# A change to a kernel

A Trainium2 kernel in raw Bass. Each change is traced through the code before it is run; then its result is given, and at the end why.

## The inputs

The reference program's inputs, by name, type and shape:

~~~text
x: float32 [8, 256, 256]
ctx_2048: float32 [8, 256, 512]
itok_Bx1_68_817: int32 [8, 1]
mask_BxS2_fk1: float32 [8, 256]
mask_BxS2_ik0: int32 [8, 256]
mask_BxS2_if0: int32 [8, 256]
L0_attn_wq_w: float32 [256, 256]
L0_attn_wk_w: float32 [256, 256]
L0_attn_wv_w: float32 [256, 256]
L0_attn_q_norm_w: float32 [256]
L0_attn_k_norm_w: float32 [256]
L0_attn_alpha_w: float32 [1, 16384]
L0_attn_theta_w: float32 [1, 16384]
L0_attn_eta_w: float32 [1, 16384]
L0_attn_mem_w0: float32 [512, 256]
L0_attn_mem_w1: float32 [256, 512]
L0_attn_mem_ln_w: float32 [256]
L0_xattn_W_src: float32 [512, 512]
L0_xattn_b_src: float32 [512]
L0_xattn_W_tgt: float32 [256, 256]
L0_xattn_b_tgt: float32 [256]
L0_xattn_W_out: float32 [256, 512]
L0_xattn_b_out: float32 [256]
L0_ffn_Wg: float32 [8, 256, 256]
L0_ffn_Wu: float32 [8, 256, 256]
L0_ffn_Wd: float32 [8, 256, 256]
L0_ffn_Wr: float32 [256, 8]
L0_ffn_temperature: float32 [1]
L1_attn_W_toP: float32 [256, 128]
L1_attn_W_U: float32 [256, 128, 4]
L1_attn_W_F: float32 [256, 128]
L1_attn_W_V: float32 [128, 4]
L1_attn_W_lam: float32 [128, 64]
L1_attn_B_mat: float32 [128, 64]
L1_attn_C_mat: float32 [64, 128]
L1_attn_W_fromP: float32 [128, 256]
L1_xattn_b: float32 [256]
L1_ffn_router_w: float32 [32, 256]
L1_ffn_router_bias: float32 [32]
L1_ffn_gate_w: float32 [32, 128, 256]
L1_ffn_up_w: float32 [32, 128, 256]
L1_ffn_down_w: float32 [32, 256, 128]
L1_ffn_sgate_w: float32 [512, 256]
L1_ffn_sup_w: float32 [512, 256]
L1_ffn_sdown_w: float32 [256, 512]
L2_attn_Wq: float32 [256, 256]
L2_attn_Wk: float32 [256, 256]
L2_attn_Wv: float32 [256, 256]
L2_attn_Wo: float32 [256, 256]
L2_attn_ln_w: float32 [256]
L2_attn_ln_b: float32 [256]
L2_xattn_b: float32 [1]
L2_ffn_w_gate: int32 [768, 256]
L2_ffn_w_up: int32 [768, 256]
L2_ffn_w_down: int32 [256, 768]
L3_attn_Wq: float32 [256, 256]
L3_attn_bq: float32 [256]
L3_attn_Wk: float32 [256, 256]
L3_attn_bk: float32 [256]
L3_attn_Wv: float32 [256, 256]
L3_attn_bv: float32 [256]
L3_attn_Wo: float32 [256, 256]
L3_attn_bo: float32 [256]
L3_attn_Wq_lsr: float32 [16, 16, 32]
L3_attn_Wk_lsr: float32 [16, 16, 32]
L3_xattn_W_in: float32 [256, 256]
L3_xattn_b_in: float32 [256]
L3_xattn_g_res: float32 [256]
L3_xattn_g_init: float32 [512]
L3_ffn_w1: float32 [256, 1024]
L3_ffn_b1: float32 [1024]
L3_ffn_w2: float32 [1024, 256]
L3_ffn_b2: float32 [256]
~~~

## The kernel

This version passes the check below. Parts that the changes do not touch are left out, as marked.

~~~python
import math
from contextlib import ExitStack
from itertools import chain
import numpy as np
import concourse.bass as bass
# ... lines 6 to 11 stand in the diff
P = 128
B, S, D = 8, 256, 256
N = B * S
NT = N // P
NG = 4
GT = N // NG
NEG = -1.0e30
PHASES = tuple(range(12))
MISC = [("ident", 128), ("ones", 128), ("half0", 128), ("half1", 128), ("tri", 128), ("iota", 256),
        ("pcol", 2), ("m16", 8), ("m32", 4), ("evo", 512), ("causal", 256), ("mhalf", 16), ("onesrow", 256)]
WCOLS = {
    0: [("wq", 512), ("wk", 512), ("wv", 512), ("gw", 768), ("qn", 256), ("kn", 256)],
    1: [("wsrc", 2048), ("wtgt", 512), ("wout", 1024), ("bk", 2), ("bt", 2), ("bv", 256), ("bo", 256)],
    2: [("wr", 16), ("temp", 1)],
    3: [("wp", 256), ("wu", 1024), ("wf", 256), ("wv", 4), ("wlam", 64), ("bm", 64), ("cm", 128), ("wfrom", 256)],
    4: [("b", 256)],
    5: [("rw", 64), ("rb", 32), ("sg", 1024), ("su", 1024), ("sd", 1024)],
# ... lines 29 to 31 left out
    9: [("wq", 512), ("wk", 512), ("wv", 512), ("wo", 512), ("bq", 2), ("bk", 2), ("bv", 256), ("bo", 256),
        ("lq", 256), ("lk", 256)],
    10: [("win", 512), ("bin", 256), ("gres", 256), ("ginit", 256), ("lt", 512)],
    11: [("w1", 2048), ("w2", 2048), ("b1", 8), ("b2", 256)],
}
STATE = [("w0T", 1024), ("w1", 1024), ("w1T", 1024), ("ln", 256)]
def total(cols):
    return sum(c for _, c in cols)
class Engine:
    def __init__(self, sem):
        self.sem, self.n, self.items, self.seen = sem, 0, [], {}
    def wait(self, *after):
        for t in after:
            if t is None:
                continue
            if isinstance(t, list):
# ... lines 48 to 50 left out
            if self.seen.get(sem.name, 0) < v:
                self.seen[sem.name] = v
                self.items.append((None, sem, v))
    def __call__(self, fn, *after, inc=True):
        self.wait(*after)
        if inc:
            self.n += 1
        self.items.append((fn, self.sem if inc else None, 1))
        return (self.sem, self.n) if inc else None
    def now(self):
        return (self.sem, self.n) if self.n else None
    def play(self, eng):
        for fn, sem, v in self.items:
            if fn is None:
                eng.wait_ge(sem, v)
            else:
                ins = fn(eng)
                if sem is not None:
# ... lines 69 to 72 left out
class Slot:
    def __init__(self, ap):
        self.ap, self.free, self.done = ap, None, None
class Ring:
    def __init__(self, aps):
        self.slots, self.i = [a if isinstance(a, Slot) else Slot(a) for a in aps], 0
    def take(self):
        s = self.slots[self.i % len(self.slots)]
        self.i += 1
        return s
def program(nc, a, out):
    with ExitStack() as ctx:
# ... lines 85 to 88 left out
        V, A, G, T, SP = (Engine(sem(n)) for n in ("s_dve", "s_act", "s_pool", "s_pe", "s_sp"))
        banks = [Slot(ctx.enter_context(nc.psum_tensor(f"ps{i}", [P, 512], F32))[:, :]) for i in range(8)]
        X = sb("X", NT * D)[:, :].rearrange("p (t d) -> p t d", d=D)
        XN = sb("XN", NT * D)[:, :].rearrange("p (t d) -> p t d", d=D)
        XT = sb("XT", 2 * N)[:, :].rearrange("p (k n) -> p k n", k=2)
# ... lines 94 to 96 left out
        SML = sb("SML", 1024)
        SCRN = 14848
        SCR = sb("SCR", SCRN)
# ... lines 100 to 105 left out
        C = carve(CST, MISC)
        ident, ones = C["ident"], C["ones"]
        def scratch(start=0):
            at = [start]
            def get(cols):
                at[0] += cols
                assert at[0] <= SCRN, at[0]
                return SCR[:, at[0] - cols:at[0]]
            return get
        f_x, f_c = [Flow(sem(f"f_x{g}")) for g in range(NG)], Flow(sem("f_c"))
# ... lines 116 to 119 left out
        def dma(flow, dst, src, *after):
            flow.n += 16
            SP.wait(*after)
            SP.items.append((lambda e: e.dma_start(dst, src), flow.sem, 16))
            return (flow.sem, flow.n)
        def mm(ps, lhsT, rhs, start, stop, *after, inc=False):
            return T(lambda e: e.matmul(ps, lhsT, rhs, start=start, stop=stop), *after, inc=inc)
        def group(ps, pairs, *after, inc=True):
            for i, (l, r) in enumerate(pairs):
                t = mm(ps, l, r, i == 0, i == len(pairs) - 1, *(after if i == 0 else ()),
                       inc=inc and i == len(pairs) - 1)
            return t
        def tr(ps, src, *after, inc=False):
            return T(lambda e: e.transpose(ps, src, ident), *after, inc=inc)
        def tt(q, o, i0, i1, op, *after):
            return q(lambda e: e.tensor_tensor(o, i0, i1, op), *after)
        def ts(q, o, i0, s1, s2, op0, op1, *after):
            if op1 is None:
                return q(lambda e: e.tensor_scalar(o, i0, s1, None, op0), *after)
            return q(lambda e: e.tensor_scalar(o, i0, s1, s2, op0, op1), *after)
        def stt(o, i0, s, i1, op0, op1, *after):
            return V(lambda e: e.scalar_tensor_tensor(o, i0, s, i1, op0, op1), *after)
# ... lines 142 to 144 left out
        def act(o, i, f, *after, bias=0.0, scale=1.0, acc=None):
            if acc is None:
                return A(lambda e: e.activation(o, i, f, bias=bias, scale=scale), *after)
            return A(lambda e: e.activation(o, i, f, bias=bias, scale=scale, accum_out=acc), *after)
        def cp(q, o, i, *after):
            if q is A:
                return A(lambda e: e.activation(o, i, ACT.Copy), *after)
            return q(lambda e: e.tensor_copy(o, i), *after)
        def red(o, i, op, *after, absolute=False):
            if absolute:
                return V(lambda e: e.tensor_reduce(o, i, AX.X, op, apply_absolute_value=True), *after)
            return V(lambda e: e.tensor_reduce(o, i, AX.X, op), *after)
# ... lines 157 to 189 left out
        sml = SML[:, 160:1024]
# ... lines 191 to 195 left out
        class Norm:
            def __init__(self, turn):
                self.tx, self.tn, self.turn, self.age, self.rs = [None] * NG, [None] * NT, turn, {}, {}
            def ready(self, g, *after):
                self.age[g] = 0
                self.rs[g] = stats(X, 4 * g, 1e-5, V.now(), *after)
            def scale(self, g):
# ... lines 203 to 220 left out
        class Store:
            def ready(self, g, *after):
                dma(f_o, out[:, 4 * g:4 * g + 4, :], X[:, 4 * g:4 * g + 4, :], *after)
            def scale(self, g):
                pass
            tick = lambda self: None
        ring_now, now, nxt = [None], [None], [None]
# ... lines 228 to 243 left out
        def turn_tiles(src, g, ring, *after):
            done = []
# ... lines 246 to 252 left out
        def tok(t):
            return slice(t * P, (t + 1) * P)
        def psum(*which):
            return Ring([banks[i] for i in which])
        def l0_attn(w, tw):
            R = psum(*range(8))
            tx, tn = begin(R)
# ... lines 260 to 265 left out
            w1 = st["w1"].rearrange("p (k n) -> p k n", k=2)
# ... lines 267 to 357 left out
            R, RG, RF = psum(6, 7), psum(0, 1, 2, 3, 4), psum(5)
            first = keys(0, RG)
# ... lines 360 to 406 left out
            for c in range(4):
# ... lines 408 to 491 left out
                b1, b0 = [], []
# ... lines 493 to 527 left out
                got = []
# ... lines 529 to 568 left out
            for g in range(NG):
# ... lines 570 to 580 left out
                pairs = []
# ... lines 582 to 605 left out
        def attend(get, nh, dk, dh, prep, q_of, k_of, v_of, mask_of, qscale, scale, post, causal=False):
            RS, RT, RO = psum(0, 1), psum(2, 3), psum(4, 5)
            QM = Ring([get(256) for _ in range(4)])
            SM = Ring([get(512).rearrange("p (q k) -> p q k", q=2) for _ in range(4)])
            PB = Ring([get(512).rearrange("p (q k) -> p q k", q=2) for _ in range(4)])
            PT = Ring([get(512).rearrange("p (k q) -> p k q", k=2) for _ in range(3)])
            MX = Ring([sml[:, 4 * i:4 * i + 4] for i in range(6)])
            RW = Ring([sml[:, 32 + 32 * i:32 + 32 * i + 2 * nh] for i in range(2)])
            RC = Ring([sml[:, 96 + 32 * i:96 + 32 * i + 2 * nh] for i in range(2)])
            items = [(b, h) for b in range(B) for h in range(nh)]
# ... lines 616 to 621 left out
            def finish(g):
                for _ in g:
                    pass
            def mask_q(b, h):
                if h == 0:
                    finish(preps[b])
                src, tq = q_of(b, h)
                d = QM.take()
                qm[(b, h)] = (d, ts(G, d.ap, src, hm[:, h % per:h % per + 1], qscale, ALU.mult, ALU.mult, d.free, tq))
            def scores(b, h):
# ... lines 632 to 636 left out
                for q in range(2):
                    t = mm(s.ap[:, q * 256:q * 256 + kn[q]], d.ap[:, tok(q)], kk[:, 0:kn[q]], True, True, s.free, tq, tk,
                           inc=q == 1)
                d.free = t
                m, sm, rw = MX.take(), SM.take(), rowsum[b]
                src = s.ap.rearrange("p (q k) -> p q k", q=2)
# ... lines 643 to 654 left out
            def turn(b, h):
# ... lines 656 to 658 left out
                last = [(k, q) for k in range(2) for q in range(2) if k * P < kn[q]]
                for k, q in last:
                    t = tr(r.ap[:, k * 256 + q * P:k * 256 + (q + 1) * P], pb.ap[:, q, tok(k)], r.free, u,
                           inc=(k, q) == last[-1])
# ... lines 663 to 671 left out
            def value(b, h):
# ... lines 673 to 679 left out
                first, end = h * dh % 32 == 0, (h + 1) * dh % 32 == 0
# ... lines 681 to 683 left out
                for i, (k, q0) in enumerate(steps):
                    t = mm(dst[:, q0:256], va[k], pt.ap[:, k, q0:256], first and i == 0, end and i == 1, o.free, u, tv,
                           inc=i == 1)
# ... lines 687 to 734 left out
        def project(OB, OT, R, fr):
            r = R.take()
            for k in range(2):
                for q in range(2):
                    t = tr(r.ap[:, k * 256 + q * P:k * 256 + (q + 1) * P], OB[:, q, tok(k)], r.free, fr["scaled"],
                           inc=k + q == 2)
# ... lines 741 to 744 left out
        def l0_xattn(w, tw):
            R = psum(6, 7)
            get = scratch()
            tx, tn = begin(R)
# ... lines 749 to 805 left out
            def post(b, o, rc, t, v):
# ... lines 807 to 814 left out
                ub = tt(G, xx, xx, rows(w["bo"], 2), ALU.add, tn[2 * b + 1], tw)
# ... lines 816 to 826 left out
        def ctx_attention(w, tw, nh):
            R = psum(6, 7)
            get = scratch()
            tx, tn = begin(R)
# ... lines 831 to 841 left out
            else:
                mi = get(2048).bitcast(I32)
                t_i = dma(f_d[0], mi, a["ik0_row"])
                u = cp(V, amask, mi, t_i)
                u = ts(V, amask, amask, -NEG, NEG, ALU.mult, ALU.add, u)
                t_am = ts(V, amask, amask, w["b"], None, ALU.add, None, u, tw)
            KB, VB = (by_two(get, 2, 512, 2) for _ in range(2))
            if nh == 16:
                VM = Ring([get(1024).rearrange("p (e k s) -> p e k s", e=2, k=2) for _ in range(2)])
            OB, OTs = (get(512).rearrange("p (k s) -> p k s", k=2) for _ in range(2))
# ... lines 852 to 859 left out
            dh = 256 // nh
            def prep(b):
                k, v, tl = ld[b]
                if nh == 16:
# ... lines 864 to 872 left out
            def q_of(b, h):
                return XT[:, h * dh // P, b * 256:(b + 1) * 256], tx[b // 2]
            def k_of(b, h):
                return cur[b][0].ap[:, h * dh // P, :], cur[b][2]
            def v_of(b, h):
                c = 32 * (h * dh // 32)
                v = cur[b][1].ap
                return [(v[:, h % 2, k, c:c + 32] if nh == 16 else v[:, k, c:c + 32]) for k in range(2)], cur[b][3]
            def post(b, o, rc, t, v):
                for s in cur[b][0:2]:
                    s.free = t
                if b + 2 < B:
                    load(b + 2)
                yield
                yield from unturn(o, rc, nh, OTs, OB, R, fr, t, v)
                xx = X[:, 2 * b:2 * b + 2, :]
                fr["ob"] = tt(G, xx, xx, OB, ALU.add, fr["scaled"], tn[2 * b + 1])
                ended.append((b, fr["ob"]))
                if nh == 8 and 8 in PHASES and 2 <= b:
# ... lines 892 to 898 stand in the diff
            SB = Ring([get(512) for _ in range(2)])
# ... lines 900 to 928 stand in the diff
                    for i in range(2):
                        t = group(r.ap[:, i * 256:(i + 1) * 256],
                                  [(hb.ap[:, m, (2 * h + i) * P:(2 * h + i + 1) * P], wd(m)) for m in range(nh)],
                                  r.free, th)
                    if col is None:
                        i0 = 4 * g + 2 * h
                        xx = X[:, i0:i0 + 2, :].rearrange("p t d -> p (t d)")
                        r.free = tt(V, xx, xx, r.ap, ALU.add, t, last_x[i0], last_x[i0 + 1])
                        last_x[i0] = last_x[i0 + 1] = r.free
                    else:
                        for i in range(2):
                            i0 = 4 * g + 2 * h + i
# ... lines 941 to 960 stand in the diff
            return dma(flow, RING[:, s0 * 768:(s0 + per) * 768], a[name][:, n, :], *after)
        l0e = {}
        def load_l0_experts(which, *after):
            if 2 in PHASES:
                for n in which:
                    l0e[n] = ring_expert("l0e", n, 2, *after)
        l1e = {}
        def load_l1_experts(*after):
            if 5 in PHASES:
                for n in range(16):
                    l1e[n] = ring_expert("l1e", n, 1, *after)
        def top_mask(vals, n, k, mask, *after):
            m8 = sml[:, 600:728].rearrange("p (t e) -> p t e", e=8)
# ... lines 974 to 982 left out
            return ts(V, mask, mask, -2.0, None, ALU.is_equal, None, u2)
        def l0_ffn(w, tw):
            R = psum(4, 5, 6, 7)
            get = scratch()
            tx, tn = begin(R)
            wr = w["wr"].rearrange("p (k n) -> p k n", k=2)
            it = sml[:, 0:1]
            z, inh, ds, zn, wt = (get(128) for _ in range(5))
            three = lambda x: x.rearrange("p (t e) -> p t e", e=8)
            fbp = get(16 * 14).rearrange("p (t e) -> p t e", e=14)
            msk = get(16 * 14).rearrange("p (t e) -> p t e", e=14)
            weight = []
            def route():
                u0 = V(lambda e: e.reciprocal(it, w["temp"]), tw)
                um = V(lambda e: e.memset(fbp[:, :, 8:14], -1.0))
                for g in range(NG):
                    tx[g]
                b = R.take()
                for t_ in range(NT):
                    t = group(b.ap[:, 8 * t_:8 * t_ + 8], [(XT[:, k, tok(t_)], wr[:, k, :]) for k in range(2)],
                              b.free, tx[t_ // 4], tw)
                b.free = u = ts(V, z, b.ap[:, 0:128], it, None, ALU.mult, None, t, u0)
                yield
                us = act(inh, z, ACT.Sigmoid, u)
                lo = 0.5 - math.log(4.0 / 3.0)
                u = ts(V, ds, inh, -1.0 / math.e, None, ALU.add, None, us)
                u = act(ds, ds, ACT.Abs, u)
                ue = act(wt, ds, ACT.Exp, u, scale=-1.0 / 0.1)
                uf = act(fbp[:, :, 0:8], three(ds), ACT.Exp, u, scale=-1.0 / 0.3)
                yield
                u = ts(V, zn, inh, float(np.float32(lo)), None, ALU.is_ge, None, us)
                u = stt(zn, inh, 0.5, zn, ALU.is_le, ALU.mult, u)
                uw = tt(V, wt, wt, zn, ALU.mult, u, ue)
                um = yield from top_mask(fbp, 8, 2, msk, uf, um)
                u = tt(V, three(ds), fbp[:, :, 0:8], msk[:, :, 0:8], ALU.mult, um)
                yield
                c1, c2, c3 = sml[:, 16:32], sml[:, 32:48], sml[:, 48:64]
                u = red(c1, three(ds), ALU.add, u)
                u = ts(V, c1, c1, 1e-8, None, ALU.max, None, u)
                u = V(lambda e: e.reciprocal(c1, c1), u)
                u = tt(V, three(ds), three(ds), bc(c1, 8), ALU.mult, u)
                u1 = red(c2, three(wt), ALU.add, uw)
                u1 = ts(V, c3, c2, 1e-8, None, ALU.is_lt, None, u1)
                yield
                u2 = ts(V, c2, c3, -1.0, 1.0, ALU.mult, ALU.add, u1)
                u = tt(V, three(ds), three(ds), bc(c3, 8), ALU.mult, u, u1)
                u2 = tt(V, three(wt), three(wt), bc(c2, 8), ALU.mult, u2)
                u = tt(V, wt, wt, ds, ALU.add, u, u2)
                yield
                u = red(c1, three(wt), ALU.add, u)
                u = ts(V, c1, c1, 1e-8, None, ALU.max, None, u)
# ... lines 1034 to 1047 stand in the diff
            tx, tn = begin(R)
            wp = w["wp"].rearrange("p (k n) -> p k n", k=2)
            wu = w["wu"].rearrange("p (k a n) -> p k a n", k=2, a=4)
            wf = w["wf"].rearrange("p (k n) -> p k n", k=2)
            tT, lam, ui, sT = get(2048), get(2048), get(2048), get(2048)
            FG = Ring([get(512) for _ in range(2)])
            TT = Ring([get(512) for _ in range(2)])
            cuts = [slice(g * GT, (g + 1) * GT) for g in range(NG)]
            tlam, tu = [], []
            for g in range(NG):
                xs = [XT[:, k, cuts[g]] for k in range(2)]
                b = R.take()
                t = group(b.ap, [(wp[:, k, :], xs[k]) for k in range(2)], b.free, tx[g], tw)
                b.free = u = cp(V, tT[:, cuts[g]], b.ap, t)
                for i in range(4):
                    b = R.take()
                    t = group(b.ap, [(wu[:, k, i, :], xs[k]) for k in range(2)], b.free)
                    b.free = u = stt(tT[:, cuts[g]], b.ap, w["wv"][:, i:i + 1], tT[:, cuts[g]], ALU.mult, ALU.add, t, u)
                b = R.take()
                t = group(b.ap, [(wf[:, k, :], xs[k]) for k in range(2)], b.free)
# ... lines 1068 to 1070 left out
                f.free = t = mm(b.ap[0:64, :], w["wlam"], f.ap, True, True, v, b.free, inc=True)
                b.free = v = act(lam[0:64, cuts[g]], b.ap[0:64, :], ACT.Sigmoid, t)
                b = R.take()
                t = mm(b.ap[0:64, :], w["bm"], tT[:, cuts[g]], True, True, u, b.free, inc=True)
                b.free = u2 = cp(A, ui[0:64, cuts[g]], b.ap[0:64, :], t)
# ... lines 1076 to 1080 left out
                t = mm(b.ap, w["cm"][0:64, :], sT[0:64, cuts[g]], True, True, us, b.free, inc=True)
                q = TT.take()
                b.free = u = tt(V, q.ap, tT[:, cuts[g]], b.ap, ALU.add, t, q.free)
                for h in range(2):
                    b = R.take()
                    for i in range(2):
                        t = mm(b.ap[:, i * 256:(i + 1) * 256], q.ap[:, tok(2 * h + i)], w["wfrom"], True, True, u,
                               b.free, inc=True)
                    xx = X[:, 4 * g + 2 * h:4 * g + 2 * h + 2, :].rearrange("p t d -> p (t d)")
                    b.free = u = tt(V, xx, xx, b.ap, ALU.add, t, tn[4 * g + 3])
# ... lines 1091 to 1093 left out
        def l1_ffn(w, tw):
            R = psum(4, 5, 6, 7)
            get = scratch()
            tx, tn = begin(R)
            rw = w["rw"].rearrange("p (k n) -> p k n", k=2)
            sc = get(16 * 36).rearrange("p (t e) -> p t e", e=36)
            msk = get(16 * 36).rearrange("p (t e) -> p t e", e=36)
            lg = get(512).rearrange("p (t e) -> p t e", e=32)
            c1 = sml[:, 16:32]
            weight = []
            def route():
                yield
                for g in range(NG):
                    tx[g]
                b = R.take()
                for t_ in range(NT):
                    t = group(b.ap[:, 32 * t_:32 * t_ + 32], [(XT[:, k, tok(t_)], rw[:, k, :]) for k in range(2)],
                              b.free, tx[t_ // 4], tw)
                um = V(lambda e: e.memset(sc[:, :, 32:36], -1.0))
                b.free = u = tt(V, lg, b.ap.rearrange("p (t e) -> p t e", e=32), rows(w["rb"], 16), ALU.add, t)
                u1 = red(c1, lg, ALU.max, u)
                yield
                u = tt(V, lg, lg, bc(c1, 32), ALU.subtract, u1)
                u = act(lg, lg, ACT.Exp, u)
                yield
                u1 = red(c1, lg, ALU.add, u)
                u1 = V(lambda e: e.reciprocal(c1, c1), u1)
                u = tt(V, sc[:, :, 0:32], lg, bc(c1, 32), ALU.mult, u1)
                um = yield from top_mask(sc, 32, 4, msk, u, um)
                u = tt(V, lg, sc[:, :, 0:32], msk[:, :, 0:32], ALU.mult, um)
                yield
                u = red(c1, lg, ALU.add, u)
                u = ts(V, c1, c1, 1e-12, None, ALU.max, None, u)
                u = V(lambda e: e.reciprocal(c1, c1), u)
                weight.append(tt(V, lg, lg, bc(c1, 32), ALU.mult, u))
# ... lines 1129 to 1149 stand in the diff
        def quantise(dst, src, nb, kind, work, *after):
            top, floor, bits = kind
            big, small = work
            am, s, r = (small.ap[:, i * nb:(i + 1) * nb] for i in range(3))
            y, m = (big.ap[:, i * 1024:i * 1024 + nb * 128].rearrange("p (b n) -> p b n", b=nb) for i in range(2))
            u = red(am, src, ALU.max, small.free, *after, absolute=True)
            u = ts(V, s, am, 1.0 / top, None, ALU.mult, None, u)
            u = V(lambda e: e.reciprocal(r, s), u)
            yield
            for i in range(nb):
                u1 = act(y[:, i, :], src[:, i, :], ACT.Copy, u, big.free, scale=r[:, i:i + 1])
            yield
            u = ts(V, m.bitcast(I32), y.bitcast(I32), 0x7F800000, None, ALU.bitwise_and, None, u1, big.free)
            u = ts(V, m, m, floor, 1.5 * 2.0 ** (23 - bits), ALU.max, ALU.mult, u)
            yield
            u = tt(G, y, y, m, ALU.add, u)
            u = tt(G, y, y, m, ALU.subtract, u)
            yield
            for i in range(nb):
                u1 = act(dst[:, i, :], y[:, i, :], ACT.Copy, u, scale=s[:, i:i + 1])
# ... lines 1170 to 1172 left out
        def quantise_weights(work):
            for n in ("wq", "wk", "wv", "wo"):
                w4 = W[6][n].rearrange("p (b n) -> p b n", n=128)
                w6[n] = yield from quantise(w4, w4, 4, E4, work, w_tok[6])
                yield
        def l2_attn(w, tw):
            R = RG = psum(*range(8))
            get = scratch()
            _, tn = begin(RG)
            sm = [Slot(sml[:, 24 * i:24 * i + 24]) for i in range(6)]
            work = [(Slot(get(2048) if i < 5 else RING[:, 10240:12288]), sm[i]) for i in range(6)]
            wT = RING[:, 8192:10240].rearrange("p (i k n) -> p i k n", i=4, k=2)
            sets = [Slot(x) for x in (RING[:, 0:4096], RING[:, 4096:8192], WA[1][:, 64:4160], get(4096))]
            if not w6:
                for _ in quantise_weights(work[0]):
                    pass
            tws, tx = [], {}
            for i, n in enumerate(("wq", "wk", "wv", "wo")):
                w3 = w[n].rearrange("p (o n) -> p o n", o=2)
                b = RG.take()
                for k in range(2):
                    for o in range(2):
                        t = tr(b.ap[:, k * 256 + o * P:k * 256 + (o + 1) * P], w3[:, o, tok(k)], b.free, w6[n],
                               inc=k + o == 2)
# ... lines 1197 to 1216 left out
            def batch(b_, i):
# ... lines 1218 to 1244 left out
                blk = parts["qk"].rearrange("p (b n) -> p b n", n=128)
# ... lines 1246 to 1248 left out
                for c in range(2):
                    b = R.take()
                    for k in range(2):
                        for q in range(2):
                            t = tr(b.ap[:, k * 256 + q * P:k * 256 + (q + 1) * P], QK[:, q, c, tok(k)], b.free, u,
                                   inc=k + q == 2)
# ... lines 1255 to 1271 left out
                for k in range(2):
                    for q in range(2):
                        t = tr(b.ap[:, k * 256 + q * P:k * 256 + (q + 1) * P], PB[:, q, tok(k)], b.free, u2,
                               inc=k + q == 2)
# ... lines 1276 to 1287 left out
                u = yield from quantise(ob, ob, 4, E4, wk, u)
                yield
                b = R.take()
                for k in range(2):
                    for q in range(2):
                        t = tr(b.ap[:, k * 256 + q * P:k * 256 + (q + 1) * P], OB[:, q, tok(k)], b.free, u,
                               inc=k + q == 2)
                b.free = u = cp(A, parts["ot"], b.ap, t, st.free)
                yield
                b = R.take()
                for q in range(2):
                    t = group(b.ap[:, q * 256:(q + 1) * 256], [(OT[:, k, tok(q)], wT[:, 3, k, :]) for k in range(2)],
# ... lines 1300 to 1307 left out
            while b_ < B or running:
                for chain in groups:
                    if chain and next(chain[0], "end") == "end":
                        chain.pop(0)
                for g in running[:]:
                    if next(g, "end") == "end":
                        running.remove(g)
                tick()
                if b_ < B and len(running) < 4 and b_ // 2 in tx:
                    running.append(batch(b_, b_ % 4))
                    b_ += 1
        l2w = {}
        def dequantise(n, parts):
            c = 4608 // parts
            l2w[0] = ts(G, RING[:, n * c:(n + 1) * c], W[8]["wi"].bitcast(I32)[:, n * c:(n + 1) * c],
                        float(np.float32(1.0 / 127.0)), None, ALU.mult, None, w_tok[8])
        def l2_ffn(w, tw):
            R = psum(*range(8))
            get = scratch()
            tx, tn = begin(R)
            if not l2w:
                dequantise(0, 1)
            wf = RING[:, 0:4608]
# ... lines 1331 to 1338 stand in the diff
            tx, tn = begin(R)
            w3 = {n: w[n].rearrange("p (k n) -> p k n", k=2) for n in ("wq", "wk", "wv", "wo")}
            lsr = {"wq": w["lq"].rearrange("p (k n) -> p k n", k=2), "wk": w["lk"].rearrange("p (k n) -> p k n", k=2)}
            F = by_two(get, 2, 512, 2)
            QB, KB = (Ring([RING[:, o + 1024 * i:o + 1024 * (i + 1)].rearrange("p (m s) -> p m s", m=4) for i in range(2)])
                      for o in (8192, 10240))
            VM = Ring([get(1024).rearrange("p (e k s) -> p e k s", e=2, k=2) for _ in range(2)])
            VB = by_two(get, 1, 512, 2)
            junk = Ring([get(512)])
            OB, OT, OTs = (get(512).rearrange("p (k s) -> p k s", k=2) for _ in range(3))
            evo = C["evo"].rearrange("p (e s) -> p e s", e=2)
            cur, fr = {}, {}
            def prep(b):
                tx[b // 2]
                sl = slice(b * 256, (b + 1) * 256)
                slots, tqk = [], []
                for n, bias, ring in (("wq", "bq", QB), ("wk", "bk", KB)):
                    f, dst = F.take(), ring.take()
                    r = R.take()
                    for m in range(2):
                        t = group(r.ap[:, m * 256:(m + 1) * 256], [(w3[n][:, k, tok(m)], XT[:, k, sl]) for k in range(2)],
                                  r.free, tx[b // 2], tw)
                    for m in range(2):
                        u = ts(V, f.ap[:, m, :], r.ap[:, m * 256:(m + 1) * 256], w[bias][:, m:m + 1], None, ALU.add,
# ... lines 1363 to 1365 left out
                    got = []
                    for hh in range(2):
                        r = R.take()
                        for i in range(2):
                            m = 2 * i + hh
                            o = 64 * hh
                            t = mm(r.ap[:, i * 256:(i + 1) * 256], lsr[n][o:o + 64, m // 2, :], f.ap[o:o + 64, m // 2, :],
                                   True, True, u, r.free, inc=True)
                        r.free = v = evac(dst.ap.rearrange("p (i e) s -> p e i s", e=2)[:, hh, :, :],
                                          r.ap.rearrange("p (i s) -> p i s", i=2), t, dst.free)
                        got.append(v)
                        yield
                    f.free = t
                    slots.append(dst)
                    tqk.append(got)
                vm, v = VM.take(), VB.take()
                r = R.take()
                for m in range(2):
                    t = group(r.ap[:, m * 256:(m + 1) * 256],
                              [(XT[:, i, tok(2 * b + m)], w3["wv"][:, i, :]) for i in range(2)], r.free)
# ... lines 1386 to 1396 left out
            def post(b, o, rc, t, v):
# ... lines 1398 to 1405 left out
                ub = tt(G, xx, xx, rows(w["bo"], 2), ALU.add, tn[2 * b + 1], tw)
# ... lines 1407 to 1428 left out
        def l3_xattn(w, tw):
# ... lines 1430 to 1433 left out
            tx, tn = begin(R)
# ... lines 1435 to 1460 left out
            tx, held = {}, {}
            def residual(g):
# ... lines 1463 to 1466 left out
                for i in range(4 * g, 4 * g + 4):
                    ub = tt(G, X[:, i, :], X[:, i, :], w["bin"], ALU.add, tn[i], tw)
# ... lines 1469 to 1473 left out
            def marks(b_):
# ... lines 1475 to 1483 left out
                oh.free = t = group(b.ap[:, 0:256], [(ones, oh.ap[:, h, :]) for h in range(2)], b.free, v)
                b.free = v = ts(V, cn.ap, b.ap[:, 0:256], 1.0, None, ALU.min, None, t, cn.free)
                cn.free = v = V(lambda e: e.tensor_tensor_scan(pl.ap, onesrow, cn.ap, -1.0, ALU.mult, ALU.add), v, pl.free)
                b = R.take()
                for h in range(2):
                    t = group(b.ap[:, h * 256:(h + 1) * 256],
                              [(lt[:, i, tok(h)], CX[:, 2 * b_ + i, 0:256]) for i in range(2)], b.free, uc, tw)
                b.free = v3 = cp(A, dp.ap.rearrange("p h d -> p (h d)"), b.ap, t, dp.free)
                v = ts(V, pl.ap, pl.ap, 0.0, 255.0, ALU.max, ALU.min, v)
                for h in range(2):
                    pl.free = v = ts(V, sel.ap[:, h, :], pl.ap, C["pcol"][:, h:h + 1], None, ALU.is_equal, None, v, sel.free)
                held[b_] = (sel, dp, v, v3)
            def add(b_):
                sel, dp, v, v3 = held.pop(b_)
                t_x, ub = tx[b_ // 2]
                b = R.take()
                for h in range(2):
                    t = group(b.ap[:, h * 256:(h + 1) * 256],
                              [(sel.ap[:, i, tok(h)], dp.ap[:, i, :]) for i in range(2)]
                              + [(XT[:, k, tok(2 * b_ + h)], win[:, k, :]) for k in range(2)], b.free, v, v3, t_x)
                sel.free = dp.free = t
                xx = X[:, 2 * b_:2 * b_ + 2, :].rearrange("p t d -> p (t d)")
                b.free = v = tt(V, xx, xx, b.ap, ALU.add, t, ub)
                if b_ % 2:
                    final(b_ // 2, v)
            rs = chain(*(residual(g) for g in range(NG)))
            ms = {b_: marks(b_) for b_ in range(B)}
            for s in range(2):
                next(ms[s])
                next(rs)
            for b_ in range(B):
                for _ in ms[b_]:
                    pass
                for _ in range(2):
                    next(rs, None)
                if b_ + 2 < B:
                    next(ms[b_ + 2])
                add(b_)
                tick()
        def l3_ffn(w, tw):
            R = psum(*range(8))
            get = scratch()
            tx, tn = begin(R)
            w1 = w["w1"].rearrange("p (k n) -> p k n", k=2)
# ... lines 1528 to 1535 stand in the diff
            q.wait(t_c)
        nhalf, onesrow = sml[:, 863:864], C["onesrow"]
        t_half = V(lambda e: e.memset(nhalf, 0.5))
        layers = [l0_attn, l0_xattn, l0_ffn, l1_attn, ctx_attention, l1_ffn, l2_attn, ctx_attention, l2_ffn, l3_attn,
                  l3_xattn, l3_ffn]
        load_weights(PHASES[0])
        nxt[0] = Norm(PHASES[0] not in (6, 10))
        ring_now[0] = psum(*range(8))
        for g in range(NG):
            nxt[0].ready(g, t_x[g])
            if g:
                nxt[0][g - 1]
        nxt[0].scale(NG - 1)
        barrier_tok[0] = t_x
        for n, p in enumerate(PHASES):
            t = barrier_tok[0]
            now[0] = nxt[0]
            nxt[0] = Norm(PHASES[n + 1] not in (6, 10)) if n + 1 < len(PHASES) else Store()
            if n + 1 < len(PHASES) and p != 0:
                load_weights(PHASES[n + 1], t)
# ... lines 1556 to 1561 left out
            if 10 in PHASES and (p == 9 or p == 10 and n == 0):
# ... lines 1563 to 1572 left out
        def _(e):
            SP.play(e)
        @block.vector
        def _(e):
            V.play(e)
        @block.scalar
        def _(e):
            A.play(e)
        @block.gpsimd
        def _(e):
            G.play(e)
        @block.tensor
        def _(e):
# ... lines 1586 to 1620 left out
def kernel(**inputs):
# ... lines 1622 to 1629 left out
    def col(v):
# ... lines 1631 to 1643 left out
    wu = i["L1_attn_W_U"].transpose(0, 2, 1).reshape(256, 512)
# ... lines 1645 to 1692 left out
    got = r.results[0]["out_0"]
    return np.ascontiguousarray(got.transpose(1, 0, 2)).reshape(B, S, D)
~~~

## The check

Each version is built for the chip and then run in the instruction-level simulator with its race detector on. The run must end, and the outputs must be finite and agree with the reference within bounds. A version can fail by a data race, a semaphore race, a deadlock, NaN or inf, wrong values, a read of memory that it has not written, or a refusal by the build. The simulator fills memory that was never written with NaN and refuses most reads of bytes that still belong to an earlier tile.

## Change 1, to the kernel above

~~~diff
--- before.py
+++ after.py
@@ -6,6 +6,7 @@
 from concourse import mybir
 F32 = mybir.dt.float32
 I32 = mybir.dt.int32
+F16 = mybir.dt.float16
 ALU = mybir.AluOpType
 ACT = mybir.ActivationFunctionType
 AX = mybir.AxisListType
@@ -892,7 +893,58 @@
                     dequantise(b - 2, 6)
             attend(get, nh, dh, dh, prep, q_of, k_of, v_of, lambda b, q: (am3[:, b, :], t_am), float(dh ** -0.5), 1.0,
                    post)
-        def units(items, weight, tx, get, nh, t0=None, relu=None, lag=1, hb=2, bg=None, last=False, start=None):
+        def plain(wg, wu):
+            def pairs(w):
+                return lambda m, g: [(w(k, m), XT[:, k, g * GT:(g + 1) * GT]) for k in range(2)]
+            return pairs(wg), wu and pairs(wu)
+        X16 = XN.rearrange("p t d -> p (t d)").bitcast(F16).rearrange("p (g j k n) -> p g j k n", g=NG, j=2, k=2)
+        x16 = {}
+        def split_tokens(g, tx):
+            t = tx[g]
+            src = XT[:, :, g * GT:(g + 1) * GT]
+            u = A(lambda e: e.activation(X16[:, g, 0, :, :], src, ACT.Copy, scale=1024.0), t)
+            x16[g] = stt(X16[:, g, 1, :, :], src, 1024.0, X16[:, g, 0, :, :], ALU.mult, ALU.subtract, u)
+        def split_weights(batch, R, sm):
+            nb = len(batch)
+            am, mx, dg, sc, pw = (sm.ap[:, 8 * i:8 * i + nb] for i in range(5))
+            bk = sm.ap[:, 40:40 + nb]
+            for i, it in enumerate(batch):
+                u = red(am[:, i:i + 1], it["src"], ALU.max, sm.free, it["loaded"](), absolute=True)
+                yield
+            b = R.take()
+            t = tr(b.ap[0:nb, 0:P], am, u, b.free, inc=True)
+            b.free = u = red(mx[0:nb, 0:1], b.ap[0:nb, 0:P], ALU.max, t)
+            u = ts(V, dg[0:nb, :], ident[0:nb, 0:nb], mx[0:nb, 0:1], None, ALU.mult, None, u)
+            b = R.take()
+            t = mm(b.ap[:, 0:nb], ones[0:nb, :], dg[0:nb, :], True, True, u, b.free, inc=True)
+            b.free = u = cp(V, pw, b.ap[:, 0:nb], t)
+            u = ts(V, pw.bitcast(I32), pw.bitcast(I32), 0x7F800000, None, ALU.bitwise_and, None, u)
+            u = ts(V, pw, pw, 2.0 ** -100, None, ALU.max, None, u)
+            v = ts(V, bk, pw, 2.0 ** -23, None, ALU.mult, None, u)
+            u = V(lambda e: e.reciprocal(sc, pw), u)
+            u = ts(V, sc, sc, 2.0 ** 13, None, ALU.mult, None, u)
+            yield
+            for i, it in enumerate(batch):
+                s = it["slot"]
+                hi, lo = s.ap
+                t = act(hi, it["src"], ACT.Copy, u, s.free, scale=sc[:, i:i + 1])
+                t = stt(lo, it["src"], sc[:, i:i + 1], hi, ALU.mult, ALU.subtract, t)
+                it["tok"].append([t, v])
+                it["back"] = bk[:, i:i + 1]
+                yield
+            sm.free = None
+        def halves(it, nh):
+            hi, lo = (a_.rearrange("p (w k n) -> p w k n", w=2, k=2) for a_ in it["slot"].ap)
+            def pairs(w):
+                def get(m, g):
+                    got = []
+                    for k in range(2):
+                        h, l = hi[:, w, k, tok(m)], lo[:, w, k, tok(m)]
+                        got += [(h, X16[:, g, 0, k, :]), (l, X16[:, g, 0, k, :]), (h, X16[:, g, 1, k, :])]
+                    return got
+                return get
+            return pairs(0), pairs(1)
+        def units(items, weight, tx, get, nh, t0=None, relu=None, lag=1, hb=2, bg=None, last=False, start=None, rush=None):
             RG, RU, RD = psum(0, 1), psum(2, 3), psum(4, 5, 6, 7)
             ring_now[0] = RD
             HB = Ring([get(512 * nh).rearrange("p (m n) -> p m n", m=nh) for _ in range(hb)])
@@ -900,29 +952,39 @@
             pend = {}
             last_x = start or [t0] * NT
             def up(n):
-                wg, wu, wd, tw, done, col = items[n // NG]
-                g = n % NG
+                it, g = items[n // NG], n % NG
+                if "need" in it:
+                    it["need"]()
+                back = it.get("back")
                 hb = HB.take()
                 th = []
                 for m in range(nh):
                     rg = RG.take()
-                    t = group(rg.ap, [(wg(k, m), XT[:, k, g * GT:(g + 1) * GT]) for k in range(2)], rg.free, tw, tx[g])
+                    t = group(rg.ap, it["gate"](m, g), rg.free, it["tok"], tx[g], x16[g] if back is not None else None)
                     if relu is not None:
                         rg.free = u = act(hb.ap[:, m, :], rg.ap, ACT.Relu, t, hb.free, bias=relu[:, m:m + 1])
                     else:
                         ru = RU.take()
-                        t2 = group(ru.ap, [(wu(k, m), XT[:, k, g * GT:(g + 1) * GT]) for k in range(2)], ru.free)
+                        t2 = group(ru.ap, it["up"](m, g), ru.free)
                         s = SB.take()
-                        rg.free = u = act(s.ap, rg.ap, ACT.Silu, t, s.free)
-                        s.free = ru.free = u = tt(V, hb.ap[:, m, :], s.ap, ru.ap, ALU.mult, u, t2, hb.free)
+                        rg.free = u = act(s.ap, rg.ap, ACT.Silu, t, s.free, scale=1.0 if back is None else back)
+                        if back is None:
+                            u = tt(V, hb.ap[:, m, :], s.ap, ru.ap, ALU.mult, u, t2, hb.free)
+                        else:
+                            u = stt(hb.ap[:, m, :], ru.ap, back, s.ap, ALU.mult, ALU.mult, u, t2, hb.free)
+                        s.free = ru.free = u
                     th.append(u)
                     tick()
                     if bg is not None:
                         next(bg, None)
+                if g == NG - 1:
+                    it["used"] = True
+                if g == NG - 1 and back is not None:
+                    it["slot"].free = [t2, u]
                 pend[n] = (hb, th)
             def down(n):
-                wg, wu, wd, tw, done, col = items[n // NG]
-                g = n % NG
+                it, g = items[n // NG], n % NG
+                wd, col = it["wd"], it.get("col")
                 hb, th = pend.pop(n)
                 for h in range(2):
                     r = RD.take()
@@ -941,20 +1003,33 @@
                             r.free = last_x[i0] = stt(X[:, i0, :], r.ap[:, i * 256:(i + 1) * 256], col[:, i0, :],
                                                       X[:, i0, :], ALU.mult, ALU.add, t, last_x[i0], weight)
                 hb.free = t
-                if g == NG - 1 and done is not None:
-                    done(t)
+                if g == NG - 1 and "done" in it:
+                    it["done"](t)
                 if last and n // NG == len(items) - 1:
                     final(g, last_x[4 * g:4 * g + 4])
             total_n = len(items) * NG
             for n in range(total_n + lag):
                 if n < total_n:
                     up(n)
-                if bg is not None and n == (total_n - 1 if weight is None or start else lag - 1):
+                if rush is not None and n == lag - 1:
+                    rush()
+                if n == total_n - 1 and bg is not None:
                     for _ in bg:
                         pass
                 if n >= lag:
                     down(n - lag)
             return last_x
+        def in_turn(*gens):
+            gens = list(gens)
+            while gens:
+                for g in gens[:]:
+                    if next(g, "end") == "end":
+                        gens.remove(g)
+                    yield
+        def finish(*gens):
+            for g in gens:
+                for _ in g:
+                    pass
         def ring_expert(name, n, per, *after):
             s0 = (n * per) % 16
             flow = f_r[s0]
@@ -1034,14 +1109,32 @@
                 u = V(lambda e: e.reciprocal(c1, c1), u)
                 weight.append(tt(V, three(wt), three(wt), bc(c1, 8), ALU.mult, u))
             items = []
+            slots = [Slot([get(512).bitcast(F16) for _ in range(2)]) for _ in range(4)]
             for n in range(8):
                 blk = RING[:, n * 1536:(n + 1) * 1536]
                 wg = blk[:, 0:512].rearrange("p (k n) -> p k n", k=2)
                 wu = blk[:, 512:1024].rearrange("p (k n) -> p k n", k=2)
                 wd = blk[:, 1024:1536].rearrange("p (k n) -> p k n", k=2)
-                items.append((lambda k, m, w_=wg: w_[:, k, tok(m)], lambda k, m, w_=wu: w_[:, k, tok(m)],
-                              lambda m, w_=wd: w_[:, m, :], l0e[n], None, three(wt)[:, :, n:n + 1]))
-            units(items, weight, tx, get, 2, t0=tn[-1], lag=5, hb=7, bg=route(), last=True)
+                ex = dict(wd=lambda m, w_=wd: w_[:, m, :], col=three(wt)[:, :, n:n + 1], tok=[l0e[n]])
+                if n < 2:
+                    ex["gate"], ex["up"] = plain(lambda k, m, w_=wg: w_[:, k, tok(m)], lambda k, m, w_=wu: w_[:, k, tok(m)])
+                else:
+                    ex.update(src=blk[:, 0:1024], loaded=lambda n=n: l0e[n], slot=slots[n % 4])
+                    ex["gate"], ex["up"] = halves(ex, 2)
+                items.append(ex)
+            first = route()
+            splits = []
+            def paced(i):
+                while i > 2 and "used" not in items[2 * i - 3]:
+                    yield
+                yield from split_weights(items[2 * i:2 * i + 2], R, Slot(sml[:, 80 + 48 * i:128 + 48 * i]))
+            for i in range(1, 4):
+                splits.append(paced(i))
+                for ex in items[2 * i:2 * i + 2]:
+                    ex["need"] = lambda i=i: finish(xs, *splits[0:i])
+            xs = (split_tokens(g, tx) for g in range(NG))
+            units(items, weight, tx, get, 2, t0=tn[-1], lag=5, hb=7, bg=chain(first, xs, *splits), last=True,
+                  rush=lambda: finish(first))
         def l1_attn(w, tw):
             R = psum(*range(8))
             get = scratch()
@@ -1129,21 +1222,51 @@
             sg = w["sg"].rearrange("p (k n) -> p k n", k=2)
             su = w["su"].rearrange("p (k n) -> p k n", k=2)
             sd = w["sd"].rearrange("p (k n) -> p k n", k=4)
-            start = units([(lambda k, m: sg[:, k, tok(m)], lambda k, m: su[:, k, tok(m)], lambda m: sd[:, m, :], tw, None,
-                            None)], None, tx, get, 4, t0=tn[-1], lag=2, hb=3, bg=route())
+            gate, upp = plain(lambda k, m: sg[:, k, tok(m)], lambda k, m: su[:, k, tok(m)])
+            slots = [Slot([get(256).bitcast(F16) for _ in range(2)]) for _ in range(4)]
+            hid = []
+            def kept(n):
+                hid.append(get(n))
+                return hid[-1]
             items = []
             for n in range(32):
                 blk = RING[:, (n % 16) * 768:(n % 16 + 1) * 768]
-                wg = blk[:, 0:256].rearrange("p (k n) -> p k n", k=2)
-                wu = blk[:, 256:512].rearrange("p (k n) -> p k n", k=2)
-                wd = blk[:, 512:768]
+                it = dict(wd=lambda m, w_=blk[:, 512:768]: w_, col=lg[:, :, n:n + 1], src=blk[:, 0:512], tok=[],
+                          loaded=lambda n=n: l1e[n])
                 def done(t, n=n):
                     if n < 16:
                         l1e[n + 16] = ring_expert("l1e", n + 16, 1, t)
-                        items[n + 16][3].append(l1e[n + 16])
-                items.append((lambda k, m, w_=wg: w_[:, k, :], lambda k, m, w_=wu: w_[:, k, :],
-                              lambda m, w_=wd: w_, [l1e[n]] if n < 16 else [], done, lg[:, :, n:n + 1]))
-            bg = quantise_weights((Slot(get(2048)), Slot(sml[:, 64:88]))) if 6 in PHASES else None
+                it["done"] = done
+                items.append(it)
+            def paced(i):
+                while any(n not in l1e for n in range(4 * i, 4 * i + 4)) or (i > 1 and "used" not in items[4 * i - 5]):
+                    yield
+                yield from split_weights(items[4 * i:4 * i + 4], R, Slot(sml[:, 96 + 48 * i:144 + 48 * i]))
+            splits = [paced(i) for i in range(8)]
+            def ready(upto):
+                for i in range(4):
+                    items[i]["slot"] = slots[i]
+                yield
+                for g in range(NG):
+                    split_tokens(g, tx)
+                    yield
+                yield from splits[0]
+            first = route()
+            start = units([dict(gate=gate, up=upp, wd=lambda m: sd[:, m, :], tok=[tw])], None, tx, kept, 4, t0=tn[-1], lag=1,
+                          hb=2, bg=chain(first, ready(0)))
+            free = [T.now(), V.now()]
+            for h in hid[0:2]:
+                for o in (0, 512):
+                    s = Slot([h[:, o + 256 * i:o + 256 * i + 256].bitcast(F16) for i in range(2)])
+                    s.free = free
+                    slots.append(s)
+            for n, it in enumerate(items):
+                it["slot"] = slots[n % 8]
+                it["gate"], it["up"] = halves(it, 1)
+                it["need"] = lambda n=n: finish(*splits[0:n // 4 + 1])
+            bg = chain(*splits[1:])
+            if 6 in PHASES:
+                bg = in_turn(bg, quantise_weights((Slot(get(2048)), Slot(sml[:, 64:88]))))
             units(items, weight, tx, get, 1, lag=2, hb=4, bg=bg, last=True, start=start)
         E4 = (448.0, 2.0 ** -6, 3)
         E5 = (57344.0, 2.0 ** -14, 2)
@@ -1331,8 +1454,8 @@
             wg = wf[:, 0:1536].rearrange("p (k n) -> p k n", k=2)
             wu = wf[:, 1536:3072].rearrange("p (k n) -> p k n", k=2)
             wd = wf[:, 3072:4608].rearrange("p (m n) -> p m n", m=6)
-            units([(lambda k, m: wg[:, k, tok(m)], lambda k, m: wu[:, k, tok(m)], lambda m: wd[:, m, :], l2w[0], None,
-                    None)], None, tx, get, 6, t0=tn[-1], last=True)
+            gate, upp = plain(lambda k, m: wg[:, k, tok(m)], lambda k, m: wu[:, k, tok(m)])
+            units([dict(gate=gate, up=upp, wd=lambda m: wd[:, m, :], tok=[l2w[0]])], None, tx, get, 6, t0=tn[-1], last=True)
         def l3_attn(w, tw):
             R = psum(6, 7)
             get = scratch()
@@ -1528,8 +1651,8 @@
             w2 = w["w2"].rearrange("p (m n) -> p m n", m=8)
             for g in range(NG):
                 ub = tt(G, X[:, 4 * g:4 * g + 4, :], X[:, 4 * g:4 * g + 4, :], rows(w["b2"], 4), ALU.add, tn[-1], tw)
-            units([(lambda k, m: w1[:, k, tok(m)], None, lambda m: w2[:, m, :], tw, None, None)], None, tx, get, 8, t0=ub,
-                  relu=w["b1"], last=True)
+            gate, _ = plain(lambda k, m: w1[:, k, tok(m)], None)
+            units([dict(gate=gate, wd=lambda m: w2[:, m, :], tok=[tw])], None, tx, get, 8, t0=ub, relu=w["b1"], last=True)
         t_x = [dma(f_x[g], X[:, 4 * g:4 * g + 4, :], a["x"][:, 4 * g:4 * g + 4, :]) for g in range(NG)]
         t_c = dma(f_c, CST[:, :], a["cst"])
         for q in (V, A, G, T):
~~~

### Trace

1. Hunks in order.
- Header: adds `F16`.
- Before `units`: adds `plain`, `X16` (an fp16 view of `XN`), `split_tokens`, `split_weights` (two `R.take()` per batch, small columns in `sm`), and `halves`.
- `units`: items become dicts; adds `need`, `back`, `used`, `rush`, slot release and the fp16 matmul triples.
- After `units`: adds `in_turn` and `finish`.
- `l0_ffn`: four slots of 2 x `get(512)`, batches of two experts for n = 2..7, `sml[:, 80+48i:128+48i]`.
- `l1_ffn`: four slots of 2 x `get(256)`, four more cut out of `hid`, eight batches of four, `sml[:, 96+48i:144+48i]`.
- `l2_ffn`, `l3_ffn`: item format only.

2. `X16` shapes. `XN` is `[P, NT*D]` = 16*256 = 4096 fp32 columns, which is 8192 fp16. `(g j k n)` = 4*2*2*n gives n = 512 = `GT`. `X16[:, g, 0, :, :]` is [P, 2, 512] and `XT[:, :, g*GT:(g+1)*GT]` is [P, 2, 512]. The shapes agree.

3. Is `XN` still in use when `X16` is written? `XN` holds normalised tokens, which are transposed into `XT`; `tx[g]` is the token for `XT` of group g. X16 group g covers fp16 columns 2048g..2048g+2047, which are fp32 columns 1024g..1024g+1023, or tiles 4g..4g+3. That is exactly group g of `XN`. `split_tokens` reads `tx[g]` first, and the A write waits on it. A token for `XT` group g follows the transposes that read `XN` group g. The `stt` on V waits on `u`, hence transitively on `tx[g]`. Closed on the reading side.

4. Can the next layer's norm overwrite `XN` while X16 is still being read? `final(g, ...)` runs inside the last item's `down`, and the next `Norm` then writes `XN` group g. `final` calls `nxt.ready(g, ...)`, and the scale lines (203 to 220) are left out. With `lag=5` in `l0_ffn`, the last item is n = 7, units 28..31. `down(28)` runs after `up(31)` has been emitted at n = 31+; at n = 33, `down(28)`. Every `up` therefore precedes every `final`. In `l1_ffn` with lag 2, the last item has units 124..127: `down(124)` is emitted at n = 126, after `up(126)` but before `up(127)`. `final(0)` touches group 0, while `up(127)` reads X16 group 3. Group 0 is last read by `up(124)`, whose matmuls lead through `th` to `down(124)`, to `last_x`, to `final(0)`. The PE order `up(124)` to `down(124)` makes the dependency transitive. Closed for any group, because `XN` is cut by group.

5. Residual users of `XN`: do the FFN layers have the residual in `X`? `tn` are the norm tokens, and `xx = X[...]` is the residual. The FFN bodies printed read only `X` and `XT`. `Norm.turn` false (layers 6 and 10) leaves `XN` for others, but phases 2 and 5 turn. Layer 5's next is layer 6, which reads `XN` itself; its norm writes `XN` after `final`, as in step 4.

6. Is an fp16 write by A legal? SBUF destination, ACTIVATE Copy with a scale: legal. `scale=sc[:, i:i+1]` on Copy is already done in `quantise`. `stt` with fp32 inputs, fp16 in1 and fp16 output: the vector engine converts each stream. `hi` in `stt` is a flat [P, 1024] fp16 column block (`get(512).bitcast(F16)`), and `src = blk[:, 0:1024]`. The sizes match. For layer 5, `get(256).bitcast` gives 512 and `blk[:, 0:512]` gives 512. `halves` views `(w k n)` with w = 2, k = 2: 1024 gives n = 256 = 2 tiles (nh = 2), and 512 gives n = 128. In `blk`, gate is 0:512 as (k n) and up is 512:1024; order w, k, n agrees.

7. fp16 range. hi = src*1024: normalised tokens below 64 stay under 65504. Weights: `sc = 2^13/pw`, where `pw` is the power of two at or below the max, so |w*sc| < 2^14. `back = pw*2^-23` and 1/(1024*2^13) is 2^-23. Gate: Silu(scale*psum). Up: `ru*back*s`. The values are right. Dropped term lo*lo is about 2^-22 relative. Does the `Silu` scale operand `back`, a [P,1] AP, compare by `if back is None`? Yes, no truth test on an AP.

8. Where `back` is read: `back = it.get("back")` follows `it["need"]()`, so the batch has been emitted. `it["tok"].append([t, v])` gives a nested list, `tok=[l0e[n], [t, v]]`. `wait` handles lists; the left-out lines 48 to 50 hold the recursion. Earlier code passed `[l1e[n]]` with tuples inside, and `it["tok"]` of `[tw]` may nest too. A recursive `self.wait(*t)` is the natural form, but the line is unseen. `l0e[n]` is a tuple, distinct from a list.

9. `split_weights` max across partitions. `am` is [P, nb], `tr` gives [nb, P] in PSUM, reduced to `mx[0:nb, 0:1]`. Then `dg = ident*mx` [nb, nb], and `mm(ones[0:nb,:], dg)` gives [P, nb] with the column maxima. K = nb = 2 or 4, M = 128. Columns `am..pw` are 8i, `bk` at 40..47, so 48 columns. Is `mx` at columns 8..15, `dg` 16..23? Disjoint. The fp32 matmul with a single nonzero per column is exact enough, and a small error would only matter at a power-of-two edge: both `sc` and `bk` come from the same `pw`, so consistency holds.

10. PSUM in `split_weights`: `R`. In `l0_ffn` `R = psum(4,5,6,7)`, and `RD = psum(4,5,6,7)` in `units`. `Ring` keeps the same `Slot` objects, so `free` is shared between rings. Both takes set `b.free` at once before any `yield`, apart from none between. `tr` waits on `b.free`. Could a slot be taken by `down` and split while open? `down` sets `r.free` inside the loop, with no `yield` in between. For `col` non-None it sets `r.free` on each i, so the last V token covers. Closed.

11. `sml` overlap, layer 2. i = 1..3 gives 128..176, 176..224, 224..272. Used elsewhere: `it` 0, c1..c3 16..63, `top_mask` 600..727, `nhalf` 863. Layer 5: i = 0..7 gives 96..480; the quantise slot is 64..88. `c1` is 16..31. Norm statistics use unseen parts of `SML`; `sml = SML[:, 160:1024]` suggests statistics sit in 0..159. Disjoint. `sm.ap` beyond 480 is unused.

12. Scratch space, layer 2. z..wt 5*128 = 640; `fbp`, `msk` 2*224 = 448; slots 4*2*512 = 4096; sum 5184. `units`: HB 7*1024 = 7168, giving 12352; SB 2*512 = 1024, giving 13376. Limit 14848. Closed, unless lines 899 hold more; line 899 may be one small ring. Layer 5: `sc`, `msk` 2*576 = 1152; `lg` 512; slots 4*2*256 = 2048; sum 3712. First `units` nh = 4: HB 2*2048 = 4096 and SB 1024, giving 8832. Second: the quantise `get(2048)` gives 10880, HB 4*512 = 2048 gives 12928, SB 1024 gives 13952. Under 14848 by 896 columns. Fits.

13. `hid` reuse. `kept` appends HB slots first, as HB is built before SB in the printed order, `hid[0:2]` being 2048 wide each. Offsets 0 and 512, each with two of 256: covers 0..1023. Four more slots, total eight. `s.free = [T.now(), V.now()]` after the first `units`: HB readers are PE `down` matmuls and writers are V. Does `T.now()` cover the last matmul? The last `group` has inc True, so yes. PE writes complete in order, and V tokens are in-order counts on completion. A's writes go to SB. Closed. `s.free` being a list is passed to `act`, handled as a list.

14. The slot reuse in layer 5: batch i uses slots (4i..4i+3) % 8; batch 2 reuses slots of batch 0. `paced(i)` for i > 1 waits for `"used" in items[4i-5]`: i = 2 gives items[3], the last of batch 0. Then `slot.free = [t2, u]` has been set before the generator resumes? `used` is set at the end of `up`, `slot.free` right after with no yield between. Good. `t2` is the last up-group; the gate group precedes it on the PE. `u` covers `back`'s V read, though `sm` differs per batch anyway.

15. `need` for n: `finish(*splits[0:n//4+1])`. Can `finish` spin for ever at build? For batch i = 2, item 8's `need` at `up` of item 8 requires items[3] used: true. `l1e` for batch 4 (16..19): `l1e[16..19]` set by `done` of items 0..3, at `down`; finished by item 16. Batch 7: items 28..31 need `l1e[28..31]`, set by `done` of items 12..15: fine.

16. `finish` on a generator already executing? `need` is called in `up` from `units`, and bg is advanced by `next(bg)` elsewhere, not nested. `bg` as `chain` whose inner generator was exhausted by `finish`: the chain just moves on. In `l0_ffn`, `xs` as a generator expression yields after `split_tokens(g)`. Name `chain`: `l2_attn` uses `chain` as a local loop variable in its own function, `for chain in groups`, local there. Fine.

17. Final drain of `bg` at n == total_n - 1 after `up`. In layer 2, `rush` at n = 4 finishes `first`, before `down(0)` at n = 5: `weight` filled. n = 4 then `if n >= lag` false. Good: `weight` is passed as a list object, read later. `paced` loops `while ... yield` under the drain: batch 3 needs items[3] used, long true. In `paced(1)` with i > 2 false for i = 1, 2: batch 1 uses items 2,3 slots 2,3; batch 2 items 4,5 slots 0,1; batch 3 items 6,7 slots 2,3, needing items[3]. Right.

18. Layer 5 first `units`: total_n = 4, lag 1, bg drained at n = 3 after `up(3)`. `ready(0)` calls `splits[0]`, whose `paced(0)` needs `l1e[0..3]`, loaded by `load_l1_experts` earlier. If `l1e` were empty the drain would spin, but the earlier `items` code read `l1e[n]` for n < 16 at that same point. `ready` runs at generator time and uses `items`, filled already. `hb=2`, `weight` is None there and `col` None. `tx` in `split_tokens` and `start` fine.

19. X16 and PE: `it["gate"]` waits on `x16[g]` (V), which follows A's hi through `u`. `up` of layer 5 runs after `ready`. `x16` is a shared dict between layers 2 and 5: in layer 2 `back` is None for n < 2, so `x16[g]` is unread; `need` finishes `xs` for n >= 2. In layer 5, `ready` overwrites each key before use.

20. Semaphore and race check on `it["src"]` after ring reload: in layer 5 `done(t)` reloads `RING` slot n with `t`, the token of the `down` PE group. `split_weights` reads `src` on A and V. Does `t` follow them? The `down` group waits `th`, which follow the `up` matmuls, which wait on `tok = [t, v]`, the last V `stt`, itself after A. V order also covers `red`. Ordered. In-batch: every item of its own batch has its own `tok`. Quantise weights write `W[6]`, and the later loads into `RING` (`load_l1_experts(*after)`) take a barrier that is unseen.

21. Vector same-queue hazards: `red` into `am[:, i]` then `tr` waits on the last `u`, V counting in order. `sm.free` is None. `stt(lo...)` reads `sc` from V with an A wait after V `u`: covered. `cp(V, pw)` then `bk` and `reciprocal`: `reciprocal` waits on `u`. `b.free = u` for the second bank is V's copy. Does `act(hi...)` wait for loaded DMA? Through V's `red`, which waited on it. Race detection through transitive waits stands.

22. One question remains on precision guards: do fp16 matmuls need matching types? lhsT and rhs are both fp16; PSUM is fp32. `tr` of `am` [128, nb] against `ident`: output [nb, 128]. Legal. DVE reading PSUM with a single PSUM operand in `stt(hb, ru.ap, back, s.ap)`: one. `dg` start partition 0 for both inputs. No two-quadrant problem.

23. Weighing: no fault found in the printed lines. The riskiest new access is `X16` over `XN`, closed by `t = tx[g]` and by the per-group cut matching `final(g, ...)`; next is the reuse of `hid`, closed by `free = [T.now(), V.now()]`. The unseen lines (nested lists in `wait`, the Norm) leave some doubt. The forecast is a pass.

Verdict before the run: it passes the check (chance of passing: 72 in 100).

### Result

The version passed the check.

## Why change 1 passed

A near version failed with a data race:

~~~text
RaceCondition: Single-core race (core 0)
WRITE(SCR) without proper synchronization with prior op READ(SCR) which is PE instruction #1751, but this WRITE is only synchronized with PE instructions through #1748.
Prior Instruction I-16019 :  PE Matmult out=[dt.float32@ps3_set:[[512, 128], [1, 512]]] in=[dt.float16@XN_set+1024:[[8192, 128], [1, 512]], dt.float16@SCR_set+8960:[[29696, 128], [1, 128]]] start_tensor_calc=False stop_tensor_calc=False tile_size=(128, 128) tile_position=(0, 0) 
[cut]
~~~

From that version to this one:

~~~diff
--- before.py
+++ after.py
@@ -1125,6 +1125,10 @@
             first = route()
             splits = []
+            def paced(i):
+                while i > 2 and "used" not in items[2 * i - 3]:
+                    yield
+                yield from split_weights(items[2 * i:2 * i + 2], R, Slot(sml[:, 80 + 48 * i:128 + 48 * i]))
             for i in range(1, 4):
-                splits.append(split_weights(items[2 * i:2 * i + 2], R, Slot(sml[:, 80 + 48 * i:128 + 48 * i])))
+                splits.append(paced(i))
                 for ex in items[2 * i:2 * i + 2]:
                     ex["need"] = lambda i=i: finish(xs, *splits[0:i])
~~~

The easiest place to break is weight-slot reuse in `l0_ffn`. Expert n uses `slots[n % 4]`, so batch 3 (items 6, 7) rewrites slots 2 and 3, which items 2 and 3 read. `split_weights` takes `s.free` when it emits the write. `up` sets `it["slot"].free = [t2, u]` only at `g == NG - 1`. A write emitted earlier finds the old `free`, here None, and gets no wait for those matmuls. That rule comes from the code.

`paced` prevents this: for i = 3 it yields until `"used"` is in `items[3]`. `up` sets `used` and then `free` with no yield between, and item 3 comes after item 2.

The near version lacked only this gate. Its message fits: SCR offset 8960 in fp16 is slot 3's hi half (1088 columns before the slots, so 2176 + 3*2048 = 8320) plus 640, meaning up weights, k = 0, m = 1. `XN_set+1024` is group 0, j = 1, k = 0, and ps3 is an `RU` bank. The reader is therefore the up matmul of unit 12, item 3's first group. The unnamed writer is item 7's split, let through by background steps during unit 12: the added gate delays only items 6 and 7, and of these only item 7 writes slot 3. Groups 1 to 3 of item 3 had not been emitted.

The trace in hindsight. The forecast was right. Step 17 decided it ("batch 3 items 6,7 slots 2,3, needing items[3]"), with step 14 giving the `slot.free` mechanism for layer 5. Step 23 nevertheless ranked `X16` and `hid` as riskiest.

Step 18 is false: "the earlier `items` code read `l1e[n]` for n < 16 at that same point". The old code read it after the first `units` call; the new drain reads it inside that call.

Step 12 has correct sums but an empty doubt: "line 899 may be one small ring". That line is the printed `SB` ring, already counted.

Step 7 is slightly off in "normalised tokens below 64 stay under 65504": 64*1024 is 65536, so the bound is 65504/1024 = 63.96875.

Steps 4, 5, 8, 11 and 20 lean on left-out lines: the norm, list handling in `wait`, the SML layout and the load barrier. The pass settles these doubts for the simulator; a chip run is not run.

To carry over. When a generator emits writes into rotating slots whose `free` token is read at emission, check that it cannot reach a reused slot before the code emitting the last old read has stored that token.
